# A change to a kernel

A Trainium2 kernel in raw Bass. Each change is traced through the code before it is run; then its result is given, and at the end why.

## The inputs

From the reference program:

~~~python
kernel_name = 'mk_gnn_preln_d4_gnn_r8_c46b52'
~~~

The reference program's inputs, by name, type and shape:

~~~text
x: float32 [12500, 64]
src: int32 [212500]
dst: int32 [212500]
edge_attr_16: float32 [212500, 16]
edge_attr_2: float32 [212500, 2]
edge_attr_32: float32 [212500, 32]
L0_gnn_weights: float32 [2, 25, 64, 64]
L0_gnn_roots: float32 [2, 64, 64]
L0_gnn_biases: float32 [2, 64]
L0_gnn_final_w: float32 [64, 192]
L0_gnn_final_b: float32 [64]
L2_gnn_mW1: float32 [160, 128]
L2_gnn_mb1: float32 [128]
L2_gnn_mW2: float32 [128, 64]
L2_gnn_mb2: float32 [64]
L2_gnn_uW1: float32 [128, 128]
L2_gnn_ub1: float32 [128]
L2_gnn_uW2: float32 [128, 64]
L2_gnn_ub2: float32 [64]
L3_gnn_W0: float32 [64, 144]
L3_gnn_b0: float32 [64]
L3_gnn_W1: float32 [64, 144]
L3_gnn_b1: float32 [64]
L3_gnn_W2: float32 [64, 144]
L3_gnn_b2: float32 [64]
L3_gnn_g0: float32 [64]
L3_gnn_be0: float32 [64]
L3_gnn_g1: float32 [64]
L3_gnn_be1: float32 [64]
~~~

## The kernel

This version passes the check below. Parts that the changes do not touch are left out, as marked.

~~~python
import concourse.bass as bass
from concourse import mybir
from contextlib import ExitStack
P = 128
F = 64
CT = 5
CHUNKS = 3
TILES = CT * CHUNKS
UNIT = 3
SLOTS = UNIT * CHUNKS
AHEAD = 2
NB = 3
ROWS_STEP = NB * P
TAIL = 2
CELLS = 16
CELL_W = 4 * F
CAT_E = 17
SUM0_W = CELL_W + CAT_E
FEAT_E = 32
HID = 128
QW = P - FEAT_E
EPS = 1e-5
F32 = mybir.dt.float32
I32 = mybir.dt.int32
ALU = mybir.AluOpType
ACT = mybir.ActivationFunctionType
AX = mybir.AxisListType
class Sizes:
    def __init__(self, nodes, edges):
        self.nodes = nodes
        self.groups = -(-edges // (TILES * P * UNIT)) * UNIT
        self.tiles = self.groups * TILES
        self.chunks = self.groups * CHUNKS
        self.units = self.groups // UNIT
        self.rows = -(-(nodes + 1 + P) // ROWS_STEP) * ROWS_STEP
        self.blocks = self.rows // P
        self.steps = self.blocks // NB
        self.lag = self.units - self.steps + TAIL
        self.zero_from = ROWS_STEP * (self.steps - TAIL)
class Links:
    def __init__(self, dve, done, step, per_step):
        self.dve, self.done, self.base, self.per_step, self.n = dve, done, step * per_step, per_step, 0
    def __call__(self, instruction):
        self.n += 1
        instruction.then_inc(self.done, 1)
        self.dve.wait_ge(self.done, self.base + self.n)
    def end(self):
        assert self.n == self.per_step, (self.n, self.per_step)
def gnn_program(nc, z, t):
    with ExitStack() as ctx:
        def sb(name, shape, dt=F32):
            return ctx.enter_context(nc.sbuf_tensor(name, shape, dt))
        def dram(name, shape, dt=F32):
            return nc.dram_tensor(name, shape, dt).ap()
        ctx.enter_context(nc.allow_non_contiguous_dma(reason="columns of 128 indices"))
        named = {}
        loads = [0]
        def sem(name):
            if name not in named:
                named[name] = ctx.enter_context(nc.semaphore(name))
            return named[name]
        t_cell = [dram(f"t_cell{l}", (z.rows * CELLS, CELL_W)) for l in range(2)]
        t_gcn = dram("t_gcn", (z.rows, F))
        t_p = dram("t_p", (z.rows, HID))
        t_q = dram("t_q", (z.rows, HID))
        t_mp = [dram(f"t_mp{l}", (z.rows, F)) for l in range(3)]
        cell_idx = dram("cell_idx", (P, z.tiles), I32)
        coef_d = dram("coef_d", (P, z.tiles * 4))
        passes = [("spline", t_cell[0], CELL_W, dram("acc0", (z.rows, SUM0_W))),
                  ("spline", t_cell[1], CELL_W, dram("acc1", (z.rows, CELL_W))),
                  ("sum", t_gcn, F, dram("acc2", (z.rows, F))),
                  ("mlp", t_p, HID, dram("acc3", (z.rows, HID))),
                  ("sum", t_mp[0], F, dram("acc4", (z.rows, F))),
                  ("sum", t_mp[1], F, dram("acc5", (z.rows, F))),
                  ("sum", t_mp[2], F, dram("acc6", (z.rows, F)))]
        X = sb("X", [P, z.blocks, F])
        H = sb("H", [P, z.blocks, F])
        REL = sb("REL", [P, z.tiles])
        S17 = sb("S17", [P, z.blocks, CAT_E])
        INVD = sb("INVD", [P, z.blocks])
        DINV = sb("DINV", [P, z.blocks])
        MASK = sb("MASK", [P, z.blocks])
        FLAG = sb("FLAG", [P, 1], I32)
        IOTA = sb("IOTA", [P, P])
        PIDX = sb("PIDX", [P, 1])
        TRASH = sb("TRASH", [P, 1])
        IDENT = sb("IDENT", [P, P])
        LOWER = sb("LOWER", [P, P])
        CARRY = sb("CARRY", [P, P])
        DELTA = sb("DELTA", [P, z.groups])
        ROW0 = sb("ROW0", [P, P])
        ONES = sb("ONES", [P, P])
        INT = sb("INT", [P, max(P, z.blocks)], I32)
        TINY = sb("TINY", [P, 8, NB])
        SMALL = sb("SMALL", [P, 4])
        STAT = sb("STAT", [P, 4, F])
        CHUNKB = sb("CHUNKB", [P, z.chunks])
        WBASE = sb("WBASE", [P, z.chunks], I32)
        QSLOT = sb("QSLOT", [P, z.chunks])
        WK = sb("WK", [F, 25 * F])
        RFW = [sb(f"RFW{l}", [F + 1, 2 * F]) for l in range(2)]
        FW2 = sb("FW2", [F, F])
        MW1 = sb("MW1", [F + 1, 2 * HID])
        MW2 = sb("MW2", [HID, F])
        MB2 = sb("MB2", [P, F])
        UW1 = sb("UW1", [2 * F, HID])
        UB1 = sb("UB1", [HID, 1])
        UW2 = sb("UW2", [HID, F])
        UB2 = sb("UB2", [P, F])
        WDS = sb("WDS", [2 * F, 3, F])
        WE = sb("WE", [CAT_E, 3, F])
        GAM = sb("GAM", [P, 2, F])
        BET = sb("BET", [P, 2, F])
        OH = sb("OH", [P, CHUNKS, CT * P])
        IDX = sb("IDX", [P, UNIT, TILES], I32)
        COEF = sb("COEF", [P, UNIT, TILES * 4])
        EA = sb("EA", [P, UNIT, TILES * CAT_E])
        STG = sb("STG", [P, SUM0_W])
        SIDX = sb("SIDX", [P, 1], I32)
        QIDX = sb("QIDX", [P, 1], I32)
        QG = sb("QG", [P, HID])
        ROWS = sb("ROWS", [P, P])
        AG = sb("AG", [P, NB * SUM0_W])
        ST = sb("ST", [P, NB, P])
        HT = sb("HT", [P, NB * P])
        XC = sb("XC", [P, NB, F])
        SQ = sb("SQ", [P, NB, F])
        RO = sb("RO", [P, NB, F])
        SE = sb("SE", [P, NB, CAT_E])
        TP = sb("TP", [P, NB, HID])
        TQ = sb("TQ", [P, NB, HID])
        UT = sb("UT", [HID, NB * P])
        T17 = UT
        SLOT_W = CT * SUM0_W
        XW_W = CELLS * CELL_W
        g_end = SLOTS * SLOT_W
        BIG = sb("BIG", [P, g_end + 2 * XW_W])
        DSTF = BIG[:, SLOT_W:SLOT_W + z.tiles]
        SLOTF = BIG[:, SLOT_W + z.tiles:SLOT_W + 2 * z.tiles]
        SLOTI = BIG[:, SLOT_W + 2 * z.tiles:SLOT_W + 3 * z.tiles].bitcast(I32)
        big_end = g_end + 2 * XW_W
        COEFT = BIG[:, big_end - 4 * z.tiles:big_end]
        coeft = COEFT.rearrange("p (t s) -> p t s", s=4)
        XW = {"n0": [BIG[:, big_end - (3 - n) * XW_W:big_end - (2 - n) * XW_W] for n in range(3)],
              "n1": [BIG[:, big_end - (2 - n) * XW_W:big_end - (1 - n) * XW_W] for n in range(2)]}
        D = BIG[:, big_end - z.blocks * F - 2 * F:big_end - 2 * F].rearrange("p (b f) -> p b f", f=F)
        def slot(s, width, stride):
            tiles = BIG[:, s * SLOT_W:s * SLOT_W + CT * stride].rearrange("p (j w) -> p j w", w=stride)
            return tiles[:, :, 0:width]
        extra = [BIG[:, s * SLOT_W + CT * HID:s * SLOT_W + 2 * CT * HID] for s in range(SLOTS)]
        RR = [extra[c].bitcast(I32) for c in range(CHUNKS)]
        SZ = [extra[CHUNKS + c] for c in range(CHUNKS)]
        QM = [extra[2 * CHUNKS + c][:, 0:HID] for c in range(CHUNKS)]
        strides = [SUM0_W, SUM0_W, F, HID, F, F, F]
        def sums(width):
            return AG[:, 0:NB * width].rearrange("p (b c) -> p b c", c=width)
        PS = ctx.enter_context(nc.psum_tensor("PS", [P, 8 * 512], F32))
        def bank(b, cols, rows=P):
            return PS[0:rows, b * 512:b * 512 + cols]
        def blocks_of(ap, width):
            return ap.rearrange("p (b w) -> p b w", w=width)
        WIN, ROW = bank(0, SUM0_W), bank(6, P)
        HIDP = bank(1, CT * HID)
        TB = {"n0": 2, "n1": 2, "n2": 2, "n3": 2, "n4": 5, "n5": 2, "n6": 2, "n7": 2}
        RF = bank(1, NB * 2 * F)
        FB = bank(4, NB * F)
        CELL0 = 3
        PQ0 = 3
        AGG = bank(6, NB * F)
        YB = bank(3, NB * F)
        UB = bank(7, NB * P)
        T17B = 3
        MB = bank(4, NB * F)
# ... lines 174 to 177 left out
        def since(ph, what):
            return z.steps * sum(per_step[what][:int(ph[1:])])
        phase_done = sem("phase_done")
        flag_ready = sem("flag_ready")
        turn_sem = sem("turn")
        chunk_done, oh_ready, prod_ready = sem("chunk_done"), sem("oh_ready"), sem("prod_ready")
        carry_ready, win_staged, sums_landed = sem("carry_ready"), sem("win_staged"), sem("sums_landed")
        ea_copied = sem("ea_copied")
        gathered = [sem(f"gathered{s}") for s in range(SLOTS)]
        idx_in = [sem(f"idx_in{s}") for s in range(UNIT)]
        coef_in = [sem(f"coef_in{s}") for s in range(UNIT)]
# ... lines 189 to 197 left out
        CREDIT_CHUNKS = SLOTS
        CREDIT_STORE = 16
        block = ctx.enter_context(nc.Block())
        def per_route(eng, flag, fast, slow):
            with eng.If(flag):
                fast()
            with eng.Else():
                slow()
        def all_units(eng, body, node):
            with eng.Fori(0, z.lag) as u:
                for s in range(SLOTS):
                    body(u, s, False, False)
            with eng.Fori(z.lag, z.units) as u:
                for s in range(SLOTS):
                    body(u, s, False, False)
                    node(s, u - z.lag)
# ... lines 214 to 227 left out
        def tail_steps(node):
            for k in range(z.steps - TAIL, z.steps):
                for s in range(SLOTS):
                    node(s, k)
        def every_step(eng, node):
            with eng.Fori(0, z.steps) as k:
                for s in range(SLOTS):
                    node(s, k)
        def corner_pairs(v):
            row = bank(CELL0 + v, 5 * F)
            return bass.AP(row.tensor, row.offset, [row.ap[0], [F, 4], [1, 2 * F]])
        def cell_buffer(ph, b):
            return XW[ph][b % len(XW[ph])]
        def halves(ph, b, v):
            cells = cell_buffer(ph, b).rearrange("p (v u c) -> p v u c", v=4, u=4)
            upper = [cells[:, v - 1, :, 2 * F:4 * F]] if v > 0 else []
            lower = [cells[:, v, :, 0:2 * F]] if v < 4 else []
            return upper + lower
        def free_cells(eng, ph, k, b):
            n = len(XW[ph])
            mine = len(range(b % n, NB, n))
            eng.wait_ge(sem(f"{ph}_cells_stored{b % n}"), (k * mine + b // n + 1) * 16)
        def hold(eng):
            eng.sem_inc(turn_sem, 1)
        def load_flag(eng):
            eng.wait_ge(flag_ready, 1)
            return eng.value_load(FLAG[0:1, 0:1], min_val=0, max_val=1)
        @block.sync
        def _(sp):
# ... lines 257 to 287 left out
            def zero(acc, start):
                width = acc.shape[1]
                rows = acc[start:, :].rearrange("(b p) c -> p b c", p=P)
                none = AG[:, 0:width].unsqueeze(1).to_broadcast([P, (z.rows - start) // P, width])
                sp.dma_start(rows, none).then_inc(zeroed, 16)
# ... lines 293 to 308 left out
            def store_cells(ph, k, b):
                sp.wait_ge(sem(f"{ph}_xw_act"), 4 * (k * NB + b + 1) + 4)
                hold(sp)
                sp.wait_ge(sem(f"{ph}_xw_dve"), 4 * (k * NB + b + 1) + 4)
                hold(sp)
                rows = t_cell[int(ph[1:])].rearrange("(n p u) c -> n p (u c)", p=P, u=CELLS)
                n = len(XW[ph])
                sp.dma_start(rows[bass.ds(k * NB + b, 1)].rearrange("n p c -> (n p) c"), cell_buffer(ph, b)
                             ).then_inc(sem(f"{ph}_cells_stored{b % n}"), 16)
            def cells_stored(ph):
                n = len(XW[ph])
                for b in range(n):
                    sp.wait_ge(sem(f"{ph}_cells_stored{b}"), 16 + 16 * z.steps * len(range(b, NB, n)))
                    hold(sp)
            def load_sums(n, k, landed):
                ph, acc = f"n{n + 1}", passes[n][3]
                sp.wait_ge(sums_landed, landed)
                hold(sp)
                sp.wait_ge(sem("sums_used"), since(ph, "sums_used") + k + 1)
                hold(sp)
                rows = acc.rearrange("(b p) c -> p b c", p=P)
                sp.dma_start(sums(acc.shape[1]), rows[:, bass.ds(k * NB, NB), :]).then_inc(sem("sums_in"), 16)
            def store_rows(ph, table, k, source, what, ready, credit=0):
                sp.wait_ge(ready, k + 1 + credit)
                hold(sp)
                sp.dma_start(table.rearrange("(b p) c -> p b c", p=P)[:, bass.ds(k * NB, NB), :],
                             source).then_inc(sem(f"{ph}_{what}_stored"), 16)
# ... lines 336 to 375 left out
            def fast_pass(n):
                kind, table, width, acc = passes[n]
                gb, ub = z.groups * n, z.units * n
                lists = cell_idx if kind == "spline" else t["src"]
                def load_list(g, to):
                    sp.dma_start(IDX[:, to, :], lists[:, bass.ds(g * TILES, TILES)]).then_inc(idx_in[to], 16)
                    if kind == "spline":
                        sp.dma_start(COEF[:, to, :], coef_d[:, bass.ds(g * TILES * 4, TILES * 4)]
                                     ).then_inc(coef_in[to], 16)
                    if n == 0:
                        sp.dma_start(EA[:, to, :], t["ea17"].rearrange("p t c -> p (t c)")
                                     [:, bass.ds(g * TILES * CAT_E, TILES * CAT_E)]).then_inc(ea_in[to], 16)
                def load_mlp(c, to):
                    sp.dma_start(RR[to][0:QW, :], t["dst_row"][0:1, bass.ds(c * CT * P, CT * P)]
                                 .to_broadcast([QW, CT * P])).then_inc(rr_in[to], 16)
                    sp.dma_start(SZ[to][QW:P, :], t["ef"][:, bass.ds(c * CT * P, CT * P)]).then_inc(ef_in[to], 16)
                    at = sp.value_load(WBASE[0:1, bass.ds(c, 1)], min_val=0, max_val=z.nodes)
                    sp.dma_start(QM[to][0:QW, :], t_q[bass.ds(at, QW), :]).then_inc(q_in[to], 16)
                def store_window(g):
                    sp.wait_ge(win_staged, gb + g + 2)
                    hold(sp)
                    at = sp.value_load(WBASE[0:1, bass.ds(g * CHUNKS, 1)], min_val=0, max_val=z.nodes)
                    sp.dma_start(acc[bass.ds(at, P), :], STG[:, 0:acc.shape[1]]).then_inc(sums_landed, 16)
                def body(u, s, first, last):
                    c = s % CHUNKS
                    g = u * UNIT + s // CHUNKS
                    gi = s // CHUNKS
                    if c == 0 and not (last and gi + AHEAD >= UNIT):
                        if not (first and gi == 0):
                            before = [(s - CHUNKS + q) % SLOTS for q in range(CHUNKS)]
                            for q in before:
                                sp.wait_ge(gathered[q], 16 * CT * (ub + u + (1 if gi > 0 else 0)))
                                hold(sp)
                            if kind == "spline":
                                sp.wait_ge(prod_ready, CHUNKS * (gb + g))
                                hold(sp)
                            if n == 0:
                                sp.wait_ge(ea_copied, g)
                                hold(sp)
                        load_list(g + AHEAD, (gi + AHEAD) % UNIT)
                    if kind == "mlp" and not (last and s + AHEAD >= SLOTS):
                        at = u * SLOTS + s
                        if not (first and s == 0):
                            sp.wait_ge(oht_ready, at)
                            hold(sp)
                            sp.wait_ge(hid_done, at)
                            hold(sp)
                        load_mlp(at + AHEAD, (c + AHEAD) % CHUNKS)
                    if kind == "mlp" and c == 1 and not (first and gi == 0):
                        store_window(g - 1)
                    if kind != "mlp" and c == 2:
                        store_window(g)
                def node(s, k):
                    node_slot(n, s, k, CREDIT_STORE + 16 * (gb + (k + z.lag) * UNIT - 1))
                for g in range(AHEAD):
                    load_list(g, g)
                end_phase(n)
                if kind == "mlp":
                    for c in range(CHUNKS):
                        sp.dma_start(QM[c][QW:P, :], t["mw1"][2 * F:2 * F + FEAT_E, :]).then_inc(sem("mwe_in"), 16)
                    for c in range(AHEAD):
                        load_mlp(c, c)
                edged_units(sp, body, node)
                if kind == "mlp":
                    store_window(z.groups - 1)
                tail_steps(lambda s, k: node_slot(n, s, k, CREDIT_STORE + 16 * (gb + z.groups)))
            def slow_pass(n):
                kind, table, width, acc = passes[n]
                tb = z.tiles * n
                lists = cell_idx if kind == "spline" else t["src"]
                end_phase(n)
                if n == 0:
                    for of in passes:
                        zero(of[3], 0)
                    sp.wait_ge(zeroed, 16 * 2 * len(passes))
                    hold(sp)
                    sp.sem_inc(acc_clear, 1)
                def body(i, first):
                    if not first:
                        sp.wait_ge(gathered[0], 16 * (tb + i))
                        hold(sp)
                    sp.dma_start(IDX[:, 0, 0:1], lists[:, bass.ds(i, 1)]).then_inc(idx_in[0], 16)
                    if not first:
                        sp.wait_ge(chunk_done, CREDIT_CHUNKS + tb + i)
                        hold(sp)
                    if kind == "spline":
                        sp.dma_start(COEF[:, 0, 0:4], coef_d[:, bass.ds(i * 4, 4)]).then_inc(coef_in[0], 16)
                    if n == 0:
                        sp.dma_start(EA[:, 0, 0:CAT_E], t["ea17"].rearrange("p t c -> p (t c)")
                                     [:, bass.ds(i * CAT_E, CAT_E)]).then_inc(ea_in[0], 16)
                    if kind == "mlp":
                        if not first:
                            sp.wait_ge(qg_in, 16 * i)
                            hold(sp)
                        sp.dma_start(QIDX[:, :], t["dst"][:, bass.ds(i, 1)]).then_inc(qidx_in, 16)
                        sp.dma_start(SZ[0][QW:P, 0:P], t["ef"][:, bass.ds(i * P, P)]).then_inc(ef_in[0], 16)
                if kind == "mlp":
                    sp.dma_start(QM[0][QW:P, :], t["mw1"][2 * F:2 * F + FEAT_E, :]).then_inc(sem("mwe_in"), 16)
                body(0, True)
                with sp.Fori(1, z.tiles) as i:
                    body(i, False)
                sp.wait_ge(scattered, 16 * z.tiles * (n + 1))
                hold(sp)
                every_step(sp, lambda s, k: node_slot(n, s, k, CREDIT_STORE))
            with sp.Fori(0, z.steps) as k:
                for b in range(NB):
                    store_cells("n0", k, b)
            for n in range(len(passes)):
                per_route(sp, flag, lambda: fast_pass(n), lambda: slow_pass(n))
            sp.wait_ge(sem("n7_out_stored"), 16 * z.steps)
            hold(sp)
        @block.gpsimd
        def _(pool):
            ints = sem("ints")
            nc.gpsimd.iota(INT[:, 0:P], pattern=[[1, P]], base=0, channel_multiplier=0).then_inc(ints, 1)
            pool.wait_ge(ints, 1)
            nc.gpsimd.tensor_copy(IOTA[:, :], INT[:, 0:P]).then_inc(ints, 1)
            pool.wait_ge(ints, 2)
            nc.gpsimd.iota(INT[:, 0:z.blocks], pattern=[[P, z.blocks]], base=0, channel_multiplier=1).then_inc(ints, 1)
            pool.wait_ge(ints, 3)
            nc.gpsimd.tensor_copy(MASK[:, :], INT[:, 0:z.blocks]).then_inc(sem("iota_ready"), 1)
            flag = load_flag(pool)
            def fast_pass(n):
                kind, table, width, acc = passes[n]
                cb, ub = z.chunks * n, z.units * n
                with pool.Fori(0, z.units) as u:
                    for s in range(SLOTS):
                        if s % CHUNKS == 0:
                            pool.wait_ge(idx_in[s // CHUNKS], 16 * (ub + u + 1))
                        pool.wait_ge(chunk_done, cb + u * SLOTS + s + 1)
                        hold(pool)
                        to = slot(s, width, strides[n])
                        for j in range(CT):
                            at = s % CHUNKS * CT + j
                            nc.gpsimd.indirect_dma_start(
                                to[:, j, :], None, table,
                                bass.IndirectOffsetOnAxis(ap=IDX[:, s // CHUNKS, at:at + 1], axis=0)
                            ).then_inc(gathered[s], 16)
            def slow_pass(n):
                kind, table, width, acc = passes[n]
                tb = z.tiles * n
                def scatter(j):
                    pool.wait_ge(win_staged, tb + j + 2)
                    pool.wait_ge(slots_staged, tb + j + 1)
                    hold(pool)
                    nc.gpsimd.indirect_dma_start(acc, bass.IndirectOffsetOnAxis(ap=SIDX[:, 0:1], axis=0),
                                                 STG[:, 0:acc.shape[1]], None, compute_op=ALU.add
                                                 ).then_inc(scattered, 16)
                def body(i, first):
                    pool.wait_ge(idx_in[0], 16 * (tb + i + 1))
                    if not first:
                        pool.wait_ge(chunk_done, CREDIT_CHUNKS + tb + i)
                    hold(pool)
                    nc.gpsimd.indirect_dma_start(
                        slot(0, width, strides[n])[:, 0, :], None, table,
                        bass.IndirectOffsetOnAxis(ap=IDX[:, 0, 0:1], axis=0)).then_inc(gathered[0], 16)
                    if kind == "mlp":
                        pool.wait_ge(qidx_in, 16 * (i + 1))
                        hold(pool)
                        nc.gpsimd.indirect_dma_start(QG[:, :], None, t_q, bass.IndirectOffsetOnAxis(
                            ap=QIDX[:, 0:1], axis=0)).then_inc(qg_in, 16)
                    if not first:
                        scatter(i - 1)
                pool.wait_ge(acc_clear, 1)
                body(0, True)
                with pool.Fori(1, z.tiles) as i:
                    body(i, False)
                scatter(z.tiles - 1)
            for n in range(len(passes)):
                pool.wait_ge(phase_done, n + 1)
                per_route(pool, flag, lambda: fast_pass(n), lambda: slow_pass(n))
        @block.tensor
        def _(pe):
            pe.wait_ge(sem("dst_ready"), 1)
            nc.tensor.matmul(bank(7, z.chunks), ROW0[:, :], DSTF.rearrange("p (c j) -> p c j", j=CT)[:, :, 0],
                             start=True, stop=True).then_inc(sem("base_ps"), 1)
            pe.wait_ge(sem("misfits_ready"), 1)
            nc.tensor.matmul(bank(7, 1), ONES[:, :], SMALL[:, 0:1], start=True, stop=True
                             ).then_inc(sem("misfits_ps"), 1)
            pe.sem_inc(chunk_done, CREDIT_CHUNKS)
            flag = load_flag(pe)
            def turn(ph, k, r, rounds, src, cols, to=None, waits=True):
                if waits:
                    pe.wait_ge(sem(f"stage{r}"), since(ph, f"stage{r}") + k + 1)
                hold(pe)
                b0 = (TB[ph] if to is None else to) * 512
                for b in range(NB):
                    last = nc.tensor.transpose(PS[0:cols, b0 + b * P:b0 + (b + 1) * P], src[:, b, 0:cols], IDENT[:, :])
                last.then_inc(sem("turned"), 1)
            def turned_back(ph, k, r, rounds):
                pe.wait_ge(sem("copied"), since(ph, "copied") + rounds * k + r + 1)
            def cells(ph, k, b):
                for v in range(5):
                    copied = sem(f"{ph}_xw_dve" if v % 2 else f"{ph}_xw_act")
                    pe.wait_ge(copied, 4 * (k * NB + b) + (1, 2, 3, 4, 4)[v])
                    nc.tensor.matmul(bank(CELL0 + v, 5 * F), HT[0:F, b * P:(b + 1) * P],
                                     WK[:, v * 5 * F:(v + 1) * 5 * F], start=True, stop=True
                                     ).then_inc(sem(f"{ph}_xw_ps"), 1)
            def products(done, lhs, rhs, width, at):
                for b in range(NB):
                    col = at(b)
                    for n, (lh, rh) in enumerate(zip(lhs, rhs)):
                        last = nc.tensor.matmul(PS[:, col:col + width], lh[:, b * P:(b + 1) * P], rh,
                                                start=(n == 0), stop=(n == len(lhs) - 1))
                last.then_inc(done, 1)
            def node_slot(n, s, k):
                ph = f"n{n + 1}"
                if n in (0, 1):
                    if s == 1:
                        turn(ph, k, 0, 2, ST, F)
                    if s == 2:
                        turned_back(ph, k, 0, 2)
                        products(sem(f"{ph}_rf_ps"), [HT[0:F + 1, :]], [RFW[n][:, :]], 2 * F,
                                 lambda b: 512 + b * 2 * F)
                    if s == 4:
                        turn(ph, k, 1, 2, ST, F)
                    if s >= 5 and s < 5 + NB and n == 0:
                        if s == 5:
                            turned_back(ph, k, 1, 2)
                        cells(ph, k, s - 5)
                    if s == 5 and n == 1:
                        turned_back(ph, k, 1, 2)
                        products(sem("n2_f_ps"), [HT[0:F, :]], [FW2[:, :]], F, lambda b: 4 * 512 + b * F)
                if n == 2:
                    if s == 3:
                        turn(ph, k, 0, 1, ST, F)
                    if s == 4:
                        turned_back(ph, k, 0, 1)
                        pe.wait_ge(sem("n3_q_ready"), k + 1)
                        products(sem("n3_pq_ps"), [HT[0:F + 1, :]], [MW1[:, :]], 2 * HID,
                                 lambda b: (PQ0 + b // 2) * 512 + b % 2 * 2 * HID)
                if n == 3:
                    if s == 1:
                        pe.wait_ge(sem("sums_in"), since(ph, "sums_in") + 16 * (k + 1))
                        turn(ph, k, 0, 2, sums(HID), P, waits=False)
                    if s == 2:
                        turned_back(ph, k, 0, 2)
                        products(sem("n4_agg_ps"), [HT[:, :]], [MW2[:, :]], F, lambda b: 6 * 512 + b * F)
                    if s == 4:
                        turn(ph, k, 1, 2, ST, P)
                    if s == 5:
                        turned_back(ph, k, 1, 2)
                        nc.tensor.matmul(UB, UW1[:, :], HT[:, :], start=True, stop=True
                                         ).then_inc(sem("n4_u_ps"), 1)
                    if s == 6:
                        pe.wait_ge(sem("n4_u_ready"), k + 1)
                        products(sem("n4_y_ps"), [UT[:, :]], [UW2[:, :]], F, lambda b: 3 * 512 + b * F)
                if n >= 4:
                    l = n - 4
                    if s == 2:
                        turn(ph, k, 0, 2, ST, P)
                        turn(ph, k, 1, 2, SE, CAT_E, T17B)
                    if s == 3:
                        turned_back(ph, k, 1, 2)
                        products(sem(f"{ph}_m_ps"), [HT[:, :], T17[0:CAT_E, :]], [WDS[:, l, :], WE[:, l, :]], F,
                                 lambda b: 4 * 512 + b * F)
            def fast_pass(n):
                kind, table, width, acc = passes[n]
                out_w = acc.shape[1]
                cb, gb, ub = z.chunks * n, z.groups * n, z.units * n
                def carry(g):
                    pe.wait_ge(win_staged, gb + g + 1)
                    pe.wait_ge(carry_ready, gb + g + 1)
                    nc.tensor.matmul(WIN[:, 0:out_w], CARRY[:, :], STG[:, 0:out_w], start=True, stop=False)
                def sum_chunk(s):
                    src = slot(s, out_w, strides[n])
                    for j in range(CT):
                        last = nc.tensor.matmul(WIN[:, 0:out_w], OH[:, s % CHUNKS, j * P:(j + 1) * P], src[:, j, :],
                                                start=False, stop=(s % CHUNKS == CHUNKS - 1 and j == CT - 1))
                    last.then_inc(chunk_done, 1)
                def body(u, s, first, last):
                    c, g = s % CHUNKS, u * UNIT + s // CHUNKS
                    pe.wait_ge(oh_ready, cb + u * SLOTS + s + 1)
                    if kind == "spline":
                        pe.wait_ge(prod_ready, cb + u * SLOTS + s + 1)
                    else:
                        pe.wait_ge(gathered[s], 16 * CT * (ub + u + 1))
                    if n == 0 and c == 0:
                        pe.wait_ge(ea_copied, g + 1)
                    if c == 0:
                        carry(g)
                    sum_chunk(s)
                def sum_hidden(u, s):
                    pe.wait_ge(hid_ready, u * SLOTS + s + 1)
                    pe.wait_ge(oh_ready, cb + u * SLOTS + s + 1)
                    if s % CHUNKS == 0:
                        carry(u * UNIT + s // CHUNKS)
                    sum_chunk(s)
                def mlp_body(u, s, first, last):
                    at, c = u * SLOTS + s, s % CHUNKS
                    pe.wait_ge(oht_ready, at + 1)
                    pe.wait_ge(ef_in[c], 16 * (u * UNIT + s // CHUNKS + 1))
                    pe.wait_ge(q_in[c], 16 * (u * UNIT + s // CHUNKS + 1))
                    if not (first and s == 0):
                        pe.wait_ge(hid_added, at)
                    for j in range(CT):
                        done = nc.tensor.matmul(HIDP[:, j * HID:(j + 1) * HID], SZ[c][:, j * P:(j + 1) * P], QM[c],
                                                start=True, stop=True)
                    done.then_inc(hid_done, 1)
                    if s > 0:
                        sum_hidden(u, s - 1)
                    elif not first:
                        sum_hidden(u - 1, SLOTS - 1)
                def node(s, k):
                    node_slot(n, s, k)
                if kind == "mlp":
                    pe.wait_ge(sem("mwe_in"), 16 * CHUNKS)
                    edged_units(pe, mlp_body, node)
                    sum_hidden(z.units - 1, SLOTS - 1)
                else:
                    all_units(pe, body, node)
                tail_steps(node)
            def slow_pass(n):
                kind, table, width, acc = passes[n]
                out_w = acc.shape[1]
                tb = z.tiles * n
                if n == 0:
                    with pe.Fori(0, z.tiles) as i:
                        pe.wait_ge(sem("tile_staged"), i + 1)
                        nc.tensor.matmul(ROW, ROWS[:, :], IDENT[:, :], start=True, stop=True
                                         ).then_inc(sem("tile_row"), 1)
                if kind == "mlp":
                    pe.wait_ge(sem("mwe_in"), 16)
                    pe.wait_ge(sem("sz_zeroed"), 1)
                def body(i, first):
                    pe.wait_ge(row_staged, tb + i + 1)
                    nc.tensor.matmul(ROW, ROWS[:, :], IDENT[:, :], start=True, stop=True).then_inc(row_ready, 1)
                    if kind == "mlp":
                        pe.wait_ge(ef_in[0], 16 * (i + 1))
                        if not first:
                            pe.wait_ge(hid_added, i)
                        nc.tensor.matmul(HIDP[:, 0:HID], SZ[0][:, 0:P], QM[0], start=True, stop=True
                                         ).then_inc(hid_done, 1)
                        pe.wait_ge(hid_ready, i + 1)
                    pe.wait_ge(oh_ready, tb + i + 1)
                    if kind == "spline":
                        pe.wait_ge(prod_ready, tb + i + 1)
                    else:
                        pe.wait_ge(gathered[0], 16 * (tb + i + 1))
                    if n == 0:
                        pe.wait_ge(ea_copied, i + 1)
                    pe.wait_ge(win_staged, tb + i + 1)
                    nc.tensor.matmul(WIN[:, 0:out_w], OH[:, 0, 0:P], slot(0, out_w, strides[n])[:, 0, :],
                                     start=True, stop=True).then_inc(chunk_done, 1)
                body(0, True)
                with pe.Fori(1, z.tiles) as i:
                    body(i, False)
                every_step(pe, lambda s, k: node_slot(n, s, k))
            def n0(k, last):
                turned_back("n0", k, 0, 1)
                for b in range(NB):
                    if b == NB - 1 and not last:
                        turn("n0", k + 1, 0, 1, ST, F)
                    cells("n0", k, b)
            turn("n0", 0, 0, 1, ST, F)
            with pe.Fori(0, z.steps - 1) as k:
                n0(k, False)
            n0(z.steps - 1, True)
            pe.wait_ge(sem("wk1_in"), 16)
            for n in range(len(passes)):
                per_route(pe, flag, lambda: fast_pass(n), lambda: slow_pass(n))
                if n in (4, 5):
                    for s in range(2):
                        pe.wait_ge(sem(f"n{n + 1}_colsum"), s + 1)
                        nc.tensor.matmul(bank(7, F), ONES[:, :], STAT[:, 0, :], start=True, stop=True
                                         ).then_inc(sem(f"n{n + 1}_total"), 1)
        @block.scalar
        def _(act):
            copy = ACT.Copy
            for ph in ("n0", "n1"):
                act.sem_inc(sem(f"{ph}_xw_act"), 4)
            act.sem_inc(win_staged, 1)
            act.sem_inc(sem("n3_q_ready"), 1)
            def turned(ph, k, r, rounds, rows, to=HT, b=None):
                act.wait_ge(sem("turned"), since(ph, "turned") + rounds * k + r + 1)
                nc.scalar.activation(to[0:rows, :], bank(TB[ph] if b is None else b, NB * P, rows), copy
                                     ).then_inc(sem("copied"), 1)
            def root(ph, k):
                act.wait_ge(sem("var"), since(ph, "var") + k + 1)
                nc.scalar.activation(TINY[:, 3, :], TINY[:, 2, :], ACT.Sqrt).then_inc(sem("rstd"), 1)
            def cells(ph, k, b):
                free_cells(act, ph, k, b)
                for v in range(0, 5, 2):
                    act.wait_ge(sem(f"{ph}_xw_ps"), k * 5 * NB + 5 * b + v + 1)
                    for half in halves(ph, b, v):
                        nc.scalar.activation(half, corner_pairs(v), copy).then_inc(sem(f"{ph}_xw_act"), 1)
# ... lines 762 to 804 left out
            def fast_pass(n):
                kind, table, width, acc = passes[n]
                out_w = acc.shape[1]
                cb, gb, ub = z.chunks * n, z.groups * n, z.units * n
                def copy_attributes(g, gi, u):
                    act.wait_ge(ea_in[gi], 16 * (u + 1))
                    act.wait_ge(chunk_done, CHUNKS * g + CHUNKS)
                    to = BIG[:, gi * CHUNKS * SLOT_W:(gi + 1) * CHUNKS * SLOT_W].rearrange("p (j w) -> p j w", w=SUM0_W)
                    nc.scalar.activation(to[:, :, CELL_W:SUM0_W], EA[:, gi, :].rearrange("p (j w) -> p j w", w=CAT_E),
                                         copy).then_inc(ea_copied, 1)
                def stage_window(g):
                    act.wait_ge(chunk_done, CREDIT_CHUNKS + CHUNKS * (gb + g + 1))
                    act.wait_ge(sums_landed, 16 * (gb + g) + CREDIT_STORE)
                    nc.scalar.activation(STG[:, 0:out_w], WIN[:, 0:out_w], copy).then_inc(win_staged, 1)
                def relu(u, s):
                    act.wait_ge(hid_added, u * SLOTS + s + 1)
                    nc.scalar.activation(slot(s, HID, HID), slot(s, HID, HID), ACT.Relu).then_inc(hid_ready, 1)
                def body(u, s, first, last):
                    c, g = s % CHUNKS, u * UNIT + s // CHUNKS
                    if n == 0 and c == 0 and not (last and s == SLOTS - CHUNKS):
                        gi = (s // CHUNKS + 1) % UNIT
                        copy_attributes(g + 1, gi, u if gi > 0 else u + 1)
                    if c == CHUNKS - 1:
                        stage_window(g)
                def mlp_body(u, s, first, last):
                    if s > 0:
                        relu(u, s - 1)
                    elif not first:
                        relu(u - 1, SLOTS - 1)
                    if s % CHUNKS == 0 and not (first and s == 0):
                        stage_window(u * UNIT + s // CHUNKS - 1)
                def node(s, k):
                    node_slot(n, s, k)
# ... lines 838 to 841 left out
                elif n == 0:
                    copy_attributes(0, 0, 0)
                    edged_units(act, body, node)
                else:
                    all_units(act, body, node)
                tail_steps(node)
            def slow_pass(n):
# ... lines 849 to 851 left out
                def body(i, first):
                    if n == 0:
                        act.wait_ge(ea_in[0], 16 * (i + 1))
                        if not first:
                            act.wait_ge(chunk_done, CREDIT_CHUNKS + i)
                        nc.scalar.activation(slot(0, SUM0_W, SUM0_W)[:, 0, CELL_W:SUM0_W], EA[:, 0, 0:CAT_E], copy
                                             ).then_inc(ea_copied, 1)
                    if kind == "mlp":
                        act.wait_ge(hid_added, i + 1)
                        nc.scalar.activation(slot(0, HID, HID)[:, 0, :], slot(0, HID, HID)[:, 0, :], ACT.Relu
                                             ).then_inc(hid_ready, 1)
                    act.wait_ge(chunk_done, CREDIT_CHUNKS + tb + i + 1)
                    if not (n == 0 and first):
                        act.wait_ge(scattered, 16 * (tb + i))
                    nc.scalar.activation(STG[:, 0:out_w], WIN[:, 0:out_w], copy).then_inc(win_staged, 1)
# ... lines 867 to 871 left out
            def n0(k, last):
                act.wait_ge(sem("n0_xw_ps"), k * 5 * NB)
                turned("n0", k, 0, 1, F)
                for b in range(NB):
                    if b == 1 and not last:
                        root("n0", k + 1)
                    cells("n0", k, b)
# ... lines 879 to 894 left out
        def _(dve):
# ... lines 896 to 898 left out
            def link(instruction):
                count[0] += 1
                instruction.then_inc(setup, 1)
                dve.wait_ge(setup, count[0])
            def bc(ap, shape):
                return ap.unsqueeze(2).to_broadcast(shape)
# ... lines 905 to 929 left out
            def misfits(n, values, op, bound):
                bad = flat[:, 0:values.shape[1]]
                link(v.tensor_scalar(bad, values, float(bound), None, op))
                link(v.tensor_reduce(wrong[:, n:n + 1], bad, AX.X, ALU.add))
            link(v.tensor_tensor(REL[:, :].rearrange(by_chunk, j=CT), DSTF.rearrange(by_chunk, j=CT),
                                 bc(CHUNKB[:, :], [P, z.chunks, CT]), ALU.subtract))
            misfits(0, REL[:, :], ALU.is_ge, QW)
            misfits(1, REL[:, :], ALU.is_lt, 0.0)
# ... lines 938 to 948 left out
            stored = CHUNKB[:, (z.lag * UNIT - 1) * CHUNKS:].rearrange("p (u c) -> p u c", c=SLOTS)[:, 0:checks, 0] \
                if ((z.groups - z.lag * UNIT + 1) * CHUNKS) % SLOTS == 0 else \
                bass.AP(CHUNKB[:, :].tensor, CHUNKB[:, (z.lag * UNIT - 1) * CHUNKS:].offset,
                        [CHUNKB[:, :].ap[0], [SLOTS, checks]])
# ... lines 953 to 986 left out
            NF = [P, NB, F]
            def part(a, k):
                return a[:, bass.ds(k * NB, NB)]
            def norm_a(k, link):
                x = part(X, k)
                hold(dve)
                link(v.tensor_reduce(TINY[:, 0, :], x, AX.X, ALU.add))
                link(v.tensor_scalar(TINY[:, 0, :], TINY[:, 0, :], 1.0 / F, None, ALU.mult))
                link(v.tensor_tensor(XC[:, :, :], x, bc(TINY[:, 0, :], NF), ALU.subtract))
                link(v.tensor_tensor(SQ[:, :, :], XC[:, :, :], XC[:, :, :], ALU.mult))
                link(v.tensor_reduce(TINY[:, 1, :], SQ[:, :, :], AX.X, ALU.add))
                link(v.tensor_scalar(TINY[:, 1, :], TINY[:, 1, :], 1.0 / F, EPS, ALU.mult, ALU.add))
                v.reciprocal(TINY[:, 2, :], TINY[:, 1, :]).then_inc(sem("var"), 1)
            def norm_b(ph, k, link):
                link(v.tensor_scalar(XC[:, :, :], XC[:, :, :], 0.0, None, ALU.max))
                dve.wait_ge(sem("rstd"), since(ph, "rstd") + k + 1)
                hold(dve)
                link(v.tensor_tensor(part(H, k), XC[:, :, :], bc(TINY[:, 3, :], NF), ALU.mult))
            def cells(ph, k, b):
                free_cells(dve, ph, k, b)
                for q in range(1, 5, 2):
                    dve.wait_ge(sem(f"{ph}_xw_ps"), k * 5 * NB + 5 * b + q + 1)
                    for half in halves(ph, b, q):
                        v.tensor_copy(half, corner_pairs(q)).then_inc(sem(f"{ph}_xw_dve"), 1)
            def sums_arrived(ph, k):
                dve.wait_ge(sem("sums_in"), since(ph, "sums_in") + 16 * (k + 1))
                hold(dve)
            def tell(what):
                dve.sem_inc(sem(what), 1)
            links = {}
            def spline_slots(n, s, k):
                ph = f"n{n + 1}"
                per = 10 if n == 0 else 14
                if s == 0:
                    links[n] = Links(dve, sem(f"{ph}_link"), k, per)
# ... lines 1022 to 1035 left out
                if s == 2:
                    if n == 0:
# ... lines 1038 to 1040 left out
                        link(v.tensor_tensor(XC[:, :, :], XC[:, :, :], bc(TINY[:, 6, :], NF), ALU.mult))
                    else:
                        hold(dve)
                        link(v.tensor_tensor(XC[:, :, :], XC[:, :, :], bc(part(INVD, k), NF), ALU.mult))
# ... lines 1045 to 1114 left out
            def last_slots(n, s, k):
# ... lines 1116 to 1129 left out
                if s == 4:
# ... lines 1131 to 1133 left out
                    if l < 2:
                        v.tensor_tensor(part(H, k), SQ[:, :, :], bc(part(MASK, k), NF), ALU.mult
                                        ).then_inc(sem(f"{ph}_h_ready"), 1)
                    else:
                        v.tensor_tensor(part(X, k), part(X, k), SQ[:, :, :], ALU.add).then_inc(sem("n7_x_ready"), 1)
                    link.end()
            def node_slot(n, s, k):
                if n in (0, 1):
                    spline_slots(n, s, k)
                elif n == 2:
                    gcn_slots(s, k)
                elif n == 3:
                    mlp_slots(s, k)
                else:
                    last_slots(n, s, k)
            def fast_pass(n):
                kind, table, width, acc = passes[n]
                cb, gb, ub = z.chunks * n, z.groups * n, z.units * n
                shape = [P, CT, P]
                def one_hots(u, s):
                    c, g, at = s % CHUNKS, u * UNIT + s // CHUNKS, u * SLOTS + s
                    dve.wait_ge(chunk_done, cb + at + 1 + CREDIT_CHUNKS - CHUNKS)
                    if c == 0:
                        v.tensor_scalar(CARRY[:, :], IOTA[:, :], DELTA[:, bass.ds(g, 1)], None, ALU.is_equal
                                        ).then_inc(carry_ready, 1)
                    v.tensor_tensor(OH[:, c, :].rearrange("p (j e) -> p j e", e=P),
                                    bc(REL[:, bass.ds(at * CT, CT)], shape),
                                    IOTA[:, :].unsqueeze(1).to_broadcast(shape), ALU.is_equal).then_inc(oh_ready, 1)
                def body(u, s, first, last):
                    one_hots(u, s)
                    if kind == "spline":
                        gi = s // CHUNKS
                        dve.wait_ge(gathered[s], 16 * CT * (ub + u + 1))
                        dve.wait_ge(coef_in[gi], 16 * (ub + u + 1))
                        g = slot(s, CELL_W, SUM0_W).rearrange("p j (a f) -> p j a f", f=F)
                        w = COEF[:, gi, s % CHUNKS * CT * 4:(s % CHUNKS + 1) * CT * 4]
                        w = w.rearrange("p (j a) -> p j a", a=4).unsqueeze(3).to_broadcast([P, CT, 4, F])
                        v.tensor_tensor(g, g, w, ALU.mult).then_inc(prod_ready, 1)
                def add_rows(u, s):
                    dve.wait_ge(gathered[s], 16 * CT * (ub + u + 1))
                    dve.wait_ge(hid_done, u * SLOTS + s + 1)
                    rows = slot(s, HID, HID)
                    v.tensor_tensor(rows, blocks_of(HIDP, HID), rows, ALU.add).then_inc(hid_added, 1)
                def mlp_body(u, s, first, last):
                    c, at = s % CHUNKS, u * SLOTS + s
                    one_hots(u, s)
                    dve.wait_ge(rr_in[c], 16 * (u * UNIT + s // CHUNKS + 1))
                    if not (first and s < CHUNKS):
                        dve.wait_ge(hid_done, at - CHUNKS + 1)
                    v.tensor_scalar(SZ[c][0:QW, :], RR[c][0:QW, :], QSLOT[0:QW, bass.ds(at, 1)], None, ALU.is_equal
                                    ).then_inc(oht_ready, 1)
                    if s > 0:
                        add_rows(u, s - 1)
                    elif not first:
                        add_rows(u - 1, SLOTS - 1)
                def node(s, k):
                    node_slot(n, s, k)
                if kind == "mlp":
                    edged_units(dve, mlp_body, node)
                    add_rows(z.units - 1, SLOTS - 1)
                else:
                    all_units(dve, body, node)
                tail_steps(node)
            def slow_pass(n):
# ... lines 1198 to 1222 left out
                def body(i, first):
                    if not first:
                        dve.wait_ge(chunk_done, CREDIT_CHUNKS + tb + i)
                    hold(dve)
                    v.tensor_copy(ROWS[:, :], SLOTF[:, bass.ds(i, 1)].to_broadcast([P, P])).then_inc(row_staged, 1)
# ... lines 1228 to 1231 left out
                    if kind == "spline":
                        dve.wait_ge(gathered[0], 16 * (tb + i + 1))
                        dve.wait_ge(coef_in[0], 16 * (tb + i + 1))
                        g = rows.rearrange("p (a f) -> p a f", f=F)
                        v.tensor_tensor(g, g, bc(COEF[:, 0, 0:4], [P, 4, F]), ALU.mult).then_inc(prod_ready, 1)
                    if kind == "mlp":
                        dve.wait_ge(gathered[0], 16 * (tb + i + 1))
                        dve.wait_ge(hid_done, i + 1)
                        v.tensor_tensor(rows, HIDP[:, 0:HID], rows, ALU.add).then_inc(sem("hid_half"), 1)
# ... lines 1241 to 1247 left out
            def norm_stage(k):
                link = Links(dve, sem("n0_link"), k, 8)
                norm_a(k, link)
                norm_b("n0", k, link)
                hold(dve)
                v.tensor_tensor(ST[:, :, 0:F], XC[:, :, :], bc(TINY[:, 3, :], NF), ALU.mult).then_inc(sem("stage0"), 1)
                link.end()
            def n0(k, last):
                for b in range(NB):
                    if b == 1 and not last:
                        norm_stage(k + 1)
                    cells("n0", k, b)
# ... lines 1260 to 1266 left out
            for n in range(len(passes)):
                per_route(dve, flag, lambda: fast_pass(n), lambda: slow_pass(n))
                if n not in (4, 5):
                    continue
                ph, l = f"n{n + 1}", n - 4
# ... lines 1272 to 1292 left out
def kernel(**inputs):
# ... lines 1294 to 1300 left out
    def by_tile(v, fill):
        v = v.reshape(edges, -1)
        full = np.full((padded, v.shape[1]), fill, v.dtype)
        full[:edges] = v
        return np.ascontiguousarray(full.reshape(z.tiles, P, -1).transpose(1, 0, 2))
# ... lines 1306 to 1326 left out
    t = {n: nc.dram_tensor(f"in_{n}", arrays[f"in_{n}"].shape, mybir.dt.from_np(arrays[f"in_{n}"].dtype),
                           kind="ExternalInput").ap() for n in w}
    t["out"] = nc.dram_tensor("out", (z.rows, F), F32, kind="ExternalOutput").ap()
# ... lines 1330 to 1333 left out
~~~

## The check

Each version is built for the chip and then run in the instruction-level simulator with its race detector on. The run must end, and the outputs must be finite and agree with the reference within bounds. A version can fail by a data race, a semaphore race, a deadlock, NaN or inf, wrong values, a read of memory that it has not written, or a refusal by the build. The simulator fills memory that was never written with NaN and refuses most reads of bytes that still belong to an earlier tile. The race detector takes semaphore waits and drains, with what follows from them, as order. Queue order serves between TensorE's matmuls and transposes, except in the row-tile case below; on another engine it does not order a compute instruction's write after an earlier compute instruction's read, whatever the distance. It also counts as data races, when nothing orders them, two engines on one PSUM bank and 32-partition quadrant, reads included; two matmuls from different row tiles of one tiling mode into one bank and quadrant; and two Pool instructions in which different Q7 cores both read or both write the same 16 partitions, the cores being counted from each operand's start partition. A wait on an engine's compute instruction covers its earlier compute instructions. Most reads of SBUF or PSUM bytes last written under another tensor's name are refused, padding included.

## Change 1, to the kernel above

~~~diff
--- before.py
+++ after.py
@@ -637,9 +637,11 @@
                     pe.wait_ge(win_staged, gb + g + 1)
                     pe.wait_ge(carry_ready, gb + g + 1)
                     nc.tensor.matmul(WIN[:, 0:out_w], CARRY[:, :], STG[:, 0:out_w], start=True, stop=False)
-                def sum_chunk(s):
+                def sum_chunk(s, u=None):
                     src = slot(s, out_w, strides[n])
                     for j in range(CT):
+                        if u is not None:
+                            pe.wait_ge(gathered[s], 16 * CT * (ub + u) + 16 * (j + 1))
                         last = nc.tensor.matmul(WIN[:, 0:out_w], OH[:, s % CHUNKS, j * P:(j + 1) * P], src[:, j, :],
                                                 start=False, stop=(s % CHUNKS == CHUNKS - 1 and j == CT - 1))
                     last.then_inc(chunk_done, 1)
@@ -648,13 +650,11 @@
                     pe.wait_ge(oh_ready, cb + u * SLOTS + s + 1)
                     if kind == "spline":
                         pe.wait_ge(prod_ready, cb + u * SLOTS + s + 1)
-                    else:
-                        pe.wait_ge(gathered[s], 16 * CT * (ub + u + 1))
                     if n == 0 and c == 0:
                         pe.wait_ge(ea_copied, g + 1)
                     if c == 0:
                         carry(g)
-                    sum_chunk(s)
+                    sum_chunk(s, u if kind == "sum" else None)
                 def sum_hidden(u, s):
                     pe.wait_ge(hid_ready, u * SLOTS + s + 1)
                     pe.wait_ge(oh_ready, cb + u * SLOTS + s + 1)
~~~

### Trace

1. The hunks, in order.
 - Hunk 1a: `sum_chunk(s, u=None)` gains an optional unit index. It still reads `OH`, `slot(s, ...)` and writes `WIN` (bank 0).
 - Hunk 1b: inside the `j` loop, when `u` is given, PE waits on `gathered[s]` for `16 * CT * (ub + u) + 16 * (j + 1)` before each matmul.
 - Hunk 2a: the `else` wait in `body`, `gathered[s] >= 16 * CT * (ub + u + 1)`, is removed.
 - Hunk 2b: `body` passes `u` only for kind "sum", that is n = 2, 4, 5, 6.

2. Do the spline and mlp passes keep their order? For spline, `u` is None and `prod_ready` still guards the products; DVE itself waits for `gathered[s]` at the full count. For mlp, `sum_hidden` calls `sum_chunk(s)` after `hid_ready`, which follows `hid_added`, and `add_rows` waits for the full count. `body` is not used for mlp. These are unchanged.

3. Arithmetic of the new waits. With CT = 5, a slot gains 80 per unit. Pass n = 2 has `ub = 2 * z.units`. At u = 0, s = 0 the waits are 160·units + 16, +32, +48, +64, +80. At a middle u they start at 80·(ub+u) + 16. At u = units−1, s = 8 the last is 80·(ub+units), exactly what that pass posts. All are reachable, so there is no deadlock from counts. The last wait equals the removed one, so `chunk_done` still follows all five gathers.

4. Does moving the wait past `carry(g)` harm anything? `carry` reads `CARRY` and `STG` and writes `WIN`; none of these is a gather destination. It waits for `win_staged` at gb+g+1 and for `carry_ready`, so WIN reuse is still ordered. It does not need the gather. Closed by those two waits.

5. Is a slot refilled while still being read? Pool waits `chunk_done, cb + u * SLOTS + s + 1`, with 9 credits given by `pe.sem_inc(chunk_done, CREDIT_CHUNKS)`. So it needs real chunk cb+9(u−1)+s to be complete, which is the previous use of the slot. SP reloads `IDX` after the full `gathered` counts. Both remain, since PE increments only on the last matmul.

6. Who raises `gathered[s]`, and can a partial value name one gather? Pool issues, for j in 0..4 with no wait between them:
 `nc.gpsimd.indirect_dma_start(to[:, j, :], None, table, ...).then_inc(gathered[s], 16)`.
 All five DMAs are in flight on one semaphore. At n = 2, u = 0, s = 0, take the base B = 160·units. PE waits for B+16 and then reads `src[:, 0, :]`. Does B+16 mean that gather 0 has landed?

7. The Trainium skill, on DMA bandwidth and descriptors, says that each of the 16 SDMA engines posts its own +1 after its own data, and that with two DMAs in flight on one semaphore a wait for a lower multiple of 16 can pass before the earlier DMA has fully landed, because the later one's early completions fill the count. It also states that nothing orders DMAs across the engines. So B+16 can be met by, say, 12 increments of gather 0 and 4 of gather 1. Increments of gathers 1 to 4 may all contribute. The same holds for B+32, B+48 and B+64; only B+80 is unambiguous.

8. Does another line order the five? The Pool loop has its waits only before j = 0 (`idx_in`, `chunk_done`). One issuing queue gives issue order, not completion. SP waits only for full counts. DVE does nothing with the gathered data in a sum pass. PE's `oh_ready` covers the one-hots only. Nothing closes it.

9. Do two faults follow from this? The wait itself can be met by different increments: a semaphore race. Behind it, the matmul for j = 0..3 reads `slot(s)` columns that its gather may still be writing: a data race. The wait comes before the matmul, so the ambiguous wait is met first.

10. Other places: `u` is a loop register, or a unit index for the unseen `edged_units`; the sum passes use `all_units`, whose printed part passes `u` in both loops. Matmul operands, banks and shapes do not change. The slow route keeps its own body with one gather in flight on `gathered[0]` at a time. The left-out lines do not bear on the gather loop, which is printed whole.

11. Weighing: the carry move, slot reuse and totals hold. The partial waits on a semaphore shared by five unordered gathers do not, in every sum pass on the fast route. The forecast is a semaphore race at the first wait for B+16 in pass n = 2, with the data race on the slot as the second candidate. Numbers might well come out right, but the ordering is not established.

Verdict before the run: it fails with a semaphore race (chance of passing: 6 in 100).

### Result

The version failed with a semaphore race.

~~~text
SemaphoreRace: PE (I-7582) waits for semaphore $110 gathered0 >= 5936, which can be met by Pool (I-5392) (incremented it to 5936) and also by Pool (I-5404) (incremented it to 6000): on hardware the wait may pass after either.
~~~

## Trying a fix

Steps 6 to 8 found this fault. The message is its first case: with 37 units, B is 160 * 37 = 5920, so PE waits for 5936, which Pool's I-5392 or its I-5404, reaching 6000 = B + 80, can meet. Ordering the five gathers in Pool's loop leaves the semaphore count unchanged.

~~~diff
--- before.py
+++ after.py
@@ -508,4 +508,7 @@
                         for j in range(CT):
                             at = s % CHUNKS * CT + j
+                            if kind == "sum" and j > 0:
+                                pool.wait_ge(gathered[s], 16 * CT * (ub + u) + 16 * j)
+                                hold(pool)
                             nc.gpsimd.indirect_dma_start(
                                 to[:, j, :], None, table,
~~~

Gather j is now issued only after gathers 0 to j - 1 have landed, so each count B + 16 * (j + 1) has one set of increments behind it and PE may read that tile. The new waits count only gathers already issued, so no cycle arises; CT * 16 per unit is unchanged. The price is overlap between gathers in sum passes. Remaining risks are the higher total on turn_sem and extra loop instructions or registers, both judged small. Chance of passing: 88 in 100.

The patched version passed the check.

The run confirms that the ordered gathers give each partial count one meaning and that no other fault shows; the patched version was not run on a chip. The fault is cured with more order than the data needs: within a slot of a sum pass, each gather waits for the earlier ones, and since Pool has one queue, the gathers of later slots are issued only after those waits too. A semaphore per tile of each slot would order PE's reads without these waits, if enough semaphores are free for it; it was not tried. The 37 units are inferred by taking `u` as 0, not printed.

## Why change 1 failed

The deciding rule is from the Trainium skill's page on DMA bandwidth and descriptors: with several unordered DMAs in flight on one semaphore, a lower multiple of 16 does not show that the earliest has landed. Before the change, `pe.wait_ge(gathered[s], 16 * CT * (ub + u + 1))` asked for the total of all five. A chip can be harmed: by that page the matmul may read gather rows still stale. No chip run was made.

The trace in hindsight. The forecast was right, and by the real cause. Steps 6 to 8 decided it. Steps 3 and 5 recount correctly: 80 per unit and slot, and a refill that needs the previous use's chunk done. The data race on the slot in step 9 was not reported; the patched version closes it too, since each counted gather has landed before PE reads its tile. The finding did not rest on left-out lines.

To carry over. When a change splits one full wait on a DMA semaphore into lower thresholds, check whether several DMAs that nothing orders are in flight on that semaphore; if they are, then of that semaphore's counts only the total of all of them shows that any particular one has landed.
